# Pacing of the indirect scatter of token rows into expert slots in the MoE routing stage

A Trainium2 kernel in raw Bass, reviewed for correctness before it was run.

## The reference

~~~python
import numpy as np
import jax
import jax.numpy as jnp
def _softmax(x, axis=-1):
    return jax.nn.softmax(x, axis=axis)
def _gelu(x):
    return jax.nn.gelu(x, approximate=True)
def _silu(x):
    return jax.nn.silu(x)
def _sigmoid(x):
    return jax.nn.sigmoid(x)
def _layernorm(x, axis=-1, eps=1e-05):
    m = jnp.mean(x, axis=axis, keepdims=True)
    v = jnp.var(x, axis=axis, keepdims=True)
    return (x - m) / jnp.sqrt(v + eps)
def _scatter_add(tgt, idx, src, axis=0):
    return tgt.at[idx].add(src)
def _segment_sum(src, seg, n):
    return jax.ops.segment_sum(src, seg, n)
kernel_name = 'mk_sandwich_d2_jaxref_r8_ad774d'
def setup_inputs(seed: int=0):
    np.random.seed(seed)
    _w = jnp.asarray
    def _L0_attn_setup():
        import math
        import jax, jax.numpy as jnp
        import numpy as np
        def _alibi_slopes(n):
            def pow2_slopes(n):
                start = 2.0 ** (-2.0 ** (-(math.log2(n) - 3)))
                return [start * start ** i for i in range(n)]
            if math.log2(n).is_integer():
                return pow2_slopes(n)
            cp2 = 2 ** math.floor(math.log2(n))
            return pow2_slopes(cp2) + _alibi_slopes(2 * cp2)[0::2][:n - cp2]
        NUM_HEADS = 16
        key = jax.random.key(seed)
        ks = jax.random.split(key, 5)
        B, S, H = (2, 256, 256)
        return {'hidden_states': jax.random.normal(ks[0], (B, S, H), jnp.float32), 'w_qkv': jax.random.normal(ks[1], (H, 3 * H), jnp.float32) * H ** (-0.5), 'b_qkv': jax.random.normal(ks[2], (3 * H,), jnp.float32) * 0.02, 'w_proj': jax.random.normal(ks[3], (H, H), jnp.float32) * H ** (-0.5), 'b_proj': jax.random.normal(ks[4], (H,), jnp.float32) * 0.02}
    _L0_attn_in = _L0_attn_setup()
    def _L0_ffn_setup():
        import jax, jax.numpy as jnp
        import numpy as np
        B, T, D = (2, 128, 256)
        E, F, K = (64, 64, 4)
        S, HS = (2, 64 * 4)
        key = jax.random.key(seed)
        ks = jax.random.split(key, 9)
        s = 0.02
        f32 = jnp.float32
        return {'x': jax.random.normal(ks[0], (B, T, D), f32), 'router_w': jax.random.normal(ks[1], (D, E), f32) * s, 'router_bias': jnp.zeros((E,), f32), 'wg': jax.random.normal(ks[2], (E, D, F), f32) * s, 'wu': jax.random.normal(ks[3], (E, D, F), f32) * s, 'wd': jax.random.normal(ks[4], (E, F, D), f32) * s, 'swg': jax.random.normal(ks[5], (S, D, HS), f32) * s, 'swu': jax.random.normal(ks[6], (S, D, HS), f32) * s, 'swd': jax.random.normal(ks[7], (S, HS, D), f32) * s}
    _L0_ffn_in = _L0_ffn_setup()
    def _L1_attn_setup():
        import jax, jax.numpy as jnp
        import numpy as np
        B, L, DM = (2, 256, 256)
        EXPAND, D_STATE, D_CONV, H, CS = (2, 128, 4, 32, 32)
        D_INNER = EXPAND * DM
        HD = D_INNER // H
        N = D_STATE
        PROJ = 2 * D_INNER + 2 * H * N + H
        key = jax.random.key(seed)
        ks = jax.random.split(key, 8)
        x = jax.random.normal(ks[0], (B, L, DM), jnp.float32)
        W_in = jax.random.normal(ks[1], (PROJ, DM), jnp.float32) * 0.02
        conv_w = jax.random.normal(ks[2], (D_INNER, 1, D_CONV), jnp.float32) * 0.2
        conv_b = jnp.zeros((D_INNER,), jnp.float32)
        A_log = jnp.full((H,), jnp.log(2.0), jnp.float32)
        D_param = jnp.ones((D_INNER,), jnp.float32)
        dt_bias = jnp.zeros((H,), jnp.float32)
        W_out = jax.random.normal(ks[3], (DM, D_INNER), jnp.float32) * 0.02
        return {'x': x, 'W_in': W_in, 'conv_w': conv_w, 'conv_b': conv_b, 'A_log': A_log, 'D_param': D_param, 'dt_bias': dt_bias, 'W_out': W_out}
    _L1_attn_in = _L1_attn_setup()
    def _L1_ffn_setup():
        import jax, jax.numpy as jnp
        import numpy as np
        key = jax.random.key(seed)
        k1, k2, k3, k4, k5 = jax.random.split(key, 5)
        B, L, H, N = (2, 256, 256, 1024)
        x = jax.random.normal(k1, (B, L, H), dtype=jnp.float32)
        W0 = jax.random.normal(k2, (N, H), dtype=jnp.float32) * (1.0 / np.sqrt(H))
        bias0 = jax.random.normal(k3, (N,), dtype=jnp.float32) * 0.02
        W1 = jax.random.normal(k4, (H, N), dtype=jnp.float32) * (1.0 / np.sqrt(N))
        bias1 = jax.random.normal(k5, (H,), dtype=jnp.float32) * 0.02
        return {'x': x, 'W0': W0, 'bias0': bias0, 'W1': W1, 'bias1': bias1}
    _L1_ffn_in = _L1_ffn_setup()
    _d = {'L0_attn_hidden_states': _L0_attn_in['hidden_states'], 'L0_attn_w_qkv': _L0_attn_in['w_qkv'], 'L0_attn_b_qkv': _L0_attn_in['b_qkv'], 'L0_attn_w_proj': _L0_attn_in['w_proj'], 'L0_attn_b_proj': _L0_attn_in['b_proj'], 'L0_ffn_router_w': _L0_ffn_in['router_w'], 'L0_ffn_router_bias': _L0_ffn_in['router_bias'], 'L0_ffn_wg': _L0_ffn_in['wg'], 'L0_ffn_wu': _L0_ffn_in['wu'], 'L0_ffn_wd': _L0_ffn_in['wd'], 'L0_ffn_swg': _L0_ffn_in['swg'], 'L0_ffn_swu': _L0_ffn_in['swu'], 'L0_ffn_swd': _L0_ffn_in['swd'], 'L1_attn_W_in': _L1_attn_in['W_in'], 'L1_attn_conv_w': _L1_attn_in['conv_w'], 'L1_attn_conv_b': _L1_attn_in['conv_b'], 'L1_attn_A_log': _L1_attn_in['A_log'], 'L1_attn_D_param': _L1_attn_in['D_param'], 'L1_attn_dt_bias': _L1_attn_in['dt_bias'], 'L1_attn_W_out': _L1_attn_in['W_out'], 'L1_ffn_W0': _L1_ffn_in['W0'], 'L1_ffn_bias0': _L1_ffn_in['bias0'], 'L1_ffn_W1': _L1_ffn_in['W1'], 'L1_ffn_bias1': _L1_ffn_in['bias1']}
    _x0 = _d['L0_attn_hidden_states']
    _d['L0_attn_hidden_states'] = jax.random.normal(jax.random.fold_in(jax.random.key(seed), 1), (8, 256, 256), dtype=_x0.dtype)
    del _x0
    return _d
def reference(L0_attn_hidden_states, L0_attn_w_qkv, L0_attn_b_qkv, L0_attn_w_proj, L0_attn_b_proj, L0_ffn_router_w, L0_ffn_router_bias, L0_ffn_wg, L0_ffn_wu, L0_ffn_wd, L0_ffn_swg, L0_ffn_swu, L0_ffn_swd, L1_attn_W_in, L1_attn_conv_w, L1_attn_conv_b, L1_attn_A_log, L1_attn_D_param, L1_attn_dt_bias, L1_attn_W_out, L1_ffn_W0, L1_ffn_bias0, L1_ffn_W1, L1_ffn_bias1):
    def _L0_attn_ref(hidden_states, w_qkv, b_qkv, w_proj, b_proj):
        import math
        import jax, jax.numpy as jnp
        import numpy as np
        def _alibi_slopes(n):
            def pow2_slopes(n):
                start = 2.0 ** (-2.0 ** (-(math.log2(n) - 3)))
                return [start * start ** i for i in range(n)]
            if math.log2(n).is_integer():
                return pow2_slopes(n)
            cp2 = 2 ** math.floor(math.log2(n))
            return pow2_slopes(cp2) + _alibi_slopes(2 * cp2)[0::2][:n - cp2]
        NUM_HEADS = 16
        B, S, H = hidden_states.shape
        nh = NUM_HEADS
        hd = H // nh
        scale = 1.0 / hd
        qkv = hidden_states @ w_qkv + b_qkv
        q, k, v = jnp.split(qkv, 3, axis=-1)
        q = q.reshape(B, S, nh, hd)
        k = k.reshape(B, S, nh, hd)
        v = v.reshape(B, S, nh, hd)
        scores = jnp.einsum('bqhd,bkhd->bhqk', q, k) * scale
        slopes = jnp.asarray(_alibi_slopes(nh), dtype=scores.dtype)
        pos = jnp.arange(S)
        rel = (pos[None, :] - pos[:, None]).astype(scores.dtype)
        bias = slopes[:, None, None] * rel[None, :, :]
        causal = pos[None, :] <= pos[:, None]
        scores = jnp.where(causal[None, None], scores + bias[None], jnp.finfo(scores.dtype).min)
        attn = jax.nn.softmax(scores, axis=-1)
        out = jnp.einsum('bhqk,bkhd->bqhd', attn, v).reshape(B, S, H)
        return out @ w_proj + b_proj
    def _L0_ffn_ref(x, router_w, router_bias, wg, wu, wd, swg, swu, swd):
        import jax, jax.numpy as jnp
        import numpy as np
        B, T, D = (2, 128, 256)
        E, F, K = (64, 64, 4)
        S, HS = (2, 64 * 4)
        b, t, d = x.shape
        flat = x.reshape(b * t, d)
        n = flat.shape[0]
        logits = flat @ router_w
        scores = jax.nn.softmax(logits, axis=-1)
        _, topk_idx = jax.lax.top_k(logits + router_bias, K)
        topk_scores = jnp.take_along_axis(scores, topk_idx, axis=-1)
        topk_scores = topk_scores / topk_scores.sum(axis=-1, keepdims=True)
        comb = jnp.zeros((n, E), dtype=flat.dtype).at[jnp.arange(n)[:, None], topk_idx].set(topk_scores)
        g = jax.nn.silu(jnp.einsum('nd,edf->nef', flat, wg))
        u = jnp.einsum('nd,edf->nef', flat, wu)
        routed = jnp.einsum('ne,nef,efd->nd', comb, g * u, wd)
        sg = jax.nn.silu(jnp.einsum('nd,sdh->nsh', flat, swg))
        su = jnp.einsum('nd,sdh->nsh', flat, swu)
        shared = jnp.einsum('nsh,shd->nd', sg * su, swd)
        return (routed + shared).reshape(b, t, d)
    def _L1_attn_ref(x, W_in, conv_w, conv_b, A_log, D_param, dt_bias, W_out):
        import jax, jax.numpy as jnp
        import numpy as np
        B, L, DM = (2, 256, 256)
        EXPAND, D_STATE, D_CONV, H, CS = (2, 128, 4, 32, 32)
        D_INNER = EXPAND * DM
        HD = D_INNER // H
        N = D_STATE
        PROJ = 2 * D_INNER + 2 * H * N + H
        b, l, _ = x.shape
        proj = x @ W_in.T
        val, gate, Bp, Cp, dt = jnp.split(proj, [D_INNER, 2 * D_INNER, 2 * D_INNER + H * N, 2 * D_INNER + 2 * H * N], axis=-1)
        vc = jax.lax.conv_general_dilated(val.transpose(0, 2, 1), conv_w, (1,), [(D_CONV - 1, 0)], dimension_numbers=('NCH', 'OIH', 'NCH'), feature_group_count=D_INNER)
        val = jax.nn.silu(vc.transpose(0, 2, 1) + conv_b)
        val = val.reshape(b, l, H, HD)
        Bp = Bp.reshape(b, l, H, N)
        Cp = Cp.reshape(b, l, H, N)
        dt = jax.nn.softplus(dt + dt_bias)
        ld = dt * -jnp.exp(A_log)
        nC = l // CS
        mask = jnp.tril(jnp.ones((CS, CS), bool))
        Dh = D_param.reshape(1, H, 1, HD)
        def chunk(h, inp):
            val_c, B_c, C_c, ld_c = inp
            cum = jnp.cumsum(ld_c, axis=1)
            cumh = cum.transpose(0, 2, 1)
            diff = jnp.where(mask, cumh[:, :, :, None] - cumh[:, :, None, :], -jnp.inf)
            CB = jnp.einsum('blhn,bmhn->bhlm', C_c, B_c)
            M = CB * jnp.exp(diff)
            val_ch = val_c.transpose(0, 2, 1, 3)
            Y = M @ val_ch + jnp.einsum('blhn,bhdn,blh->bhld', C_c, h, jnp.exp(cum)) + Dh * val_ch
            last = cum[:, -1, :]
            h_new = jnp.exp(last)[:, :, None, None] * h + jnp.einsum('blhd,blhn,blh->bhdn', val_c, B_c, jnp.exp(last[:, None, :] - cum))
            return (h_new, Y)
        inps = tuple((jnp.moveaxis(a.reshape(b, nC, CS, *a.shape[2:]), 1, 0) for a in (val, Bp, Cp, ld)))
        h0 = jnp.zeros((b, H, HD, N), jnp.float32)
        _, Ys = jax.lax.scan(chunk, h0, inps)
        Y = Ys.transpose(1, 0, 3, 2, 4).reshape(b, l, D_INNER)
        Y = Y * jax.nn.silu(gate)
        return Y @ W_out.T
    def _L1_ffn_ref(x, W0, bias0, W1, bias1):
        import jax, jax.numpy as jnp
        import numpy as np
        B, L, H = x.shape
        X = x.reshape(-1, H).astype(jnp.float16)
        D = jnp.dot(X.astype(jnp.float32), W0.T) + bias0
        D = jax.nn.gelu(D, approximate=False).astype(jnp.float16)
        E = jnp.dot(D.astype(jnp.float32), W1.T) + bias1
        return E.astype(jnp.float16).reshape(B, L, H)
    x = L0_attn_hidden_states
    x = x + _layernorm(_L0_attn_ref(_layernorm(x, axis=-1), L0_attn_w_qkv, L0_attn_b_qkv, L0_attn_w_proj, L0_attn_b_proj), axis=-1)
    x = x + _layernorm(_L0_ffn_ref(_layernorm(x, axis=-1), L0_ffn_router_w, L0_ffn_router_bias, L0_ffn_wg, L0_ffn_wu, L0_ffn_wd, L0_ffn_swg, L0_ffn_swu, L0_ffn_swd), axis=-1)
    x = x + _layernorm(_L1_attn_ref(_layernorm(x, axis=-1), L1_attn_W_in, L1_attn_conv_w, L1_attn_conv_b, L1_attn_A_log, L1_attn_D_param, L1_attn_dt_bias, L1_attn_W_out), axis=-1)
    x = x + _layernorm(_L1_ffn_ref(_layernorm(x, axis=-1), L1_ffn_W0, L1_ffn_bias0, L1_ffn_W1, L1_ffn_bias1), axis=-1)
    return x
_drawn_inputs = setup_inputs
def setup_inputs(seed=0):
    import zlib
    import numpy as np
    out = dict(_drawn_inputs(seed))
    spreads = {'L0_ffn_router_bias': (0.0, 0.1),
     'L1_attn_conv_b': (0.0, 0.1),
     'L1_attn_A_log': (0.6931471824645996, 0.59),
     'L1_attn_D_param': (1.0, 0.2),
     'L1_attn_dt_bias': (0.0, 0.753)}
    factors = {'L1_ffn_bias0': 6.191, 'L1_ffn_bias1': 4.331}
    for name, (base, spread) in spreads.items():
        noise = np.random.default_rng([zlib.crc32(name.encode()), seed]).standard_normal(out[name].shape)
        drawn = base * np.exp(spread * noise) if base else spread * noise
        out[name] = jnp.asarray(drawn.astype(out[name].dtype))
    for name, factor in factors.items():
        out[name] = (out[name] * factor).astype(out[name].dtype)
    return out
~~~

## The kernel before

This version passed the check below.

Parts that the change does not touch are left out, as marked.

~~~python
from contextlib import ExitStack
import concourse.bass as bass
from concourse import mybir
F32 = mybir.dt.float32
F32R = mybir.dt.float32r
BF16 = mybir.dt.bfloat16
F16 = mybir.dt.float16
ALU = mybir.AluOpType
ACT = mybir.ActivationFunctionType
AX = mybir.AxisListType
P = 128
D = 256
KD = D // P
B, S = 8, 256
NT = B * S // P
TOK = B * S
EPS = 1e-5
NH, HD = 16, 16
FE, TOPK = 64, 4
BIG = 3.0e38
SH, SHD, SN = 32, 16, 128
DI = SH * SHD
NC = DI // P
CHUNK = 512
NCH = TOK // CHUNK
TPC = CHUNK // P
FH = 1024
NFH = FH // P
BANKS = (range(100, 150), range(150, 200))
KEPT = range(200, 240)
class Chip:
# ... lines 32 to 34 left out
    def next_stage(self):
        self.bank = 1 - self.bank
        for sem in self.held[self.bank]:
            self.nc.release_semaphore(sem)
# ... lines 39 to 43 left out
    def sem(self, name):
        self.count += 1
        held = self.held[self.bank]
        held.append(self.nc.alloc_semaphore(f"{name}_{self.count}", num=BANKS[self.bank][len(held)]))
        return held[-1]
    def kept_sem(self, name):
        self.kept += 1
        return self.nc.alloc_semaphore(f"{name}_{self.kept}", num=KEPT[self.kept - 1])
    def memory(self, ctx):
        def sb(name, shape, dt=F32):
            self.count += 1
            return ctx.enter_context(self.nc.sbuf_tensor(f"{name}_{self.count}", shape, dt))
        def pb(name, shape):
            self.count += 1
            return ctx.enter_context(self.nc.psum_tensor(f"{name}_{self.count}", shape, F32))
# ... lines 59 to 75 left out
PAIRS = ((0, 2), (1, 1), (2, 0), (0, 1), (1, 0), (0, 0))
RUNS = (((0, 3, 0), (0, 3, 0)), ((3, 5, 0), (3, 5, 1)), ((5, 6, 0), (5, 6, 2)))
PARTS = 3
ALIBI = len(PAIRS) * HD
SHIFT = ALIBI + PARTS
STACK = SHIFT + PARTS
VW = 2 * HD
FRONT = NT // NCH
FSEQS = FRONT // 2
def stage_front(chip, x, xh, xl, ident, vpad, qk_dram, stack, consts, ins):
    nc = chip.nc
    chip.next_stage()
    NB = 2 * KD
    STEPS = NCH * NB
    PARTBUFS = 3
# ... lines 91 to 327 left out
HALF = NH // 2
UNITS = 2 * B
QUADS = 4
HEADS = [2 * g + odd for odd in range(2) for g in range(QUADS)]
ROOM = 6
LEAD = 2
FIRST_UNITS = 4
HELD = 2 * HALF
S_BANKS, T_BANKS = 3, 2
AT_BLOCK, AT_ADD = 1, 4
SECOND = 5
LAST_ADD = (UNITS + 2) * HALF + AT_ADD
NORMS = 2
OF_Y, OF_X = range(NORMS)
WBLK = 3 * D
SHARED = 4
NE = 64
RAWS = 1 + SHARED
FIRST_RAW = 1
# ... lines 347 to 370 left out
FILLS = {u: 1 for u in range(4, UNITS - 2)}
FILLS.update({UNITS - 2: 3, UNITS - 1: 3})
def stage_attention(chip, vpad, qk_dram, stack, consts, router, y, ident, blank, fill, xs_clear, ins):
    nc = chip.nc
    chip.next_stage()
    STEPS = UNITS * HALF
    LOADS = 2 * len(RUNS)
# ... lines 378 to 483 left out
                    u, h = head(n)
                    if n % HALF == 0:
                        pe.wait_ge(shift_loaded[u % 2], (u // 2 + 1) * PARTS * 16)
                    if n >= T_BANKS:
                        pe.wait_ge(exped, n - T_BANKS + 1)
                    q, k = (stack[:, u % ROOM, side, h, :] for side in range(2))
                    dst = pst[n % T_BANKS]
                    nc.tensor.matmul(dst[:, 0:S], k[:, 0:P], q, start=True, stop=False, skip_group_check=True)
                    nc.tensor.matmul(dst[:, 0:P], identb[:], mask[:], start=False, stop=True,
                                     skip_group_check=True)
                    nc.tensor.matmul(dst[:, S:3 * P], k[:, P:S], q[:, P:S], start=True, stop=False,
                                     skip_group_check=True)
                    nc.tensor.matmul(dst[:, S:3 * P], identb[:], mask[:], start=False, stop=True,
                                     skip_group_check=True).then_inc(turned, 1)
                def values(u):
                    seq, k = u // 2, u % 2
                    pe.wait_ge(exped, (u + 1) * HALF)
                    if u >= 2:
                        pe.wait_ge(normed, u - 1)
                    for odd in range(2):
                        for m, (lo, col) in enumerate(((0, 0), (P, S))):
                            for side in range(2):
                                for g in range(QUADS):
                                    h = k * HALF + 2 * g + odd
                                    left_side = (vpad[:, 2 * seq + m, h * VW:(h + 1) * VW], ones[:, odd, :])[side]
                                    last = nc.tensor.matmul(
                                        po[u % 2][g * VW:(g + 1) * VW, side, lo:S], left_side,
                                        probT[:, (u * HALF + odd * QUADS + g) % HELD, col:col + S - lo],
                                        start=(not odd and m == 0 and side == 0), stop=(odd == 1 and m == 1),
                                        skip_group_check=True)
                    last.then_inc(pv_done, 1)
                def turn(u):
                    pe.wait_ge(maxed, (u + 1) * HALF)
                    if u:
                        pe.wait_ge(shift_out, u)
                    if u > SECOND:
                        pe.wait_ge(y_ready, (u - SECOND + 1) // 2)
                    nc.tensor.transpose(misc[0:2 * HALF, 0:P], highest[:, u % 2, :, :].rearrange("p j t -> p (j t)"),
                                        ident[:]).then_inc(max_turned, 1)
                def project(seq):
                    pe.wait_ge(normed, 2 * seq + 2)
                    pe.wait_ge(shift_out, min(2 * seq + SECOND + 1, UNITS))
                    if seq:
                        pe.wait_ge(y_ready, seq)
                    for t in range(2):
                        for k in range(KD):
                            last = nc.tensor.matmul(misc[:, t * D:(t + 1) * D], oT[:, seq % 2, k, t * P:(t + 1) * P],
                                                    wproj[:, k, :], start=(k == 0), stop=(k == KD - 1),
                                                    skip_group_check=True)
                    last.then_inc(projected, 1)
                for i in range(-LEAD * HALF, LAST_ADD):
                    n = i + LEAD * HALF
                    if n < STEPS:
                        scores(n)
                    if 0 <= i < STEPS:
                        scores_turned(i)
                    if n % HALF == AT_BLOCK and 0 < n // HALF <= UNITS:
                        turn(n // HALF - 1)
                    if i % HALF == AT_BLOCK:
                        u = i // HALF - 1
                        if 0 <= u < UNITS:
                            values(u)
                        if u >= 3 and u % 2:
                            project((u - 3) // 2)
            @block.scalar
            def _(act):
                def hand_over(u):
                    act.wait_ge(max_turned, u + 1)
                    if u:
                        act.wait_ge(max_split, u)
                    nc.scalar.activation(shift[:], misc[0:2 * HALF, 0:P], ACT.Copy, scale=-1.0).then_inc(shift_out, 1)
                def weigh(n):
                    act.wait_ge(turned, n + 1)
                    if n >= HELD:
                        act.wait_ge(pv_done, n // HALF - 1)
                    nc.scalar.activation(probT[:, n % HELD, :], pst[n % T_BANKS][:, 0:3 * P], ACT.Exp
                                         ).then_inc(exped, 1)
                def high(r):
                    act.wait_ge(raw_loaded, (r + 1) * 16)
                    src, dst, _ = raw_parts(r)
                    nc.scalar.activation(dst, src, ACT.Copy).then_inc(raw_high, 1)
                for i in range(-LEAD * HALF, STEPS + HALF):
                    n = i + LEAD * HALF
                    if 0 <= i < STEPS:
                        weigh(i)
                    if n % HALF == AT_BLOCK and 0 < n // HALF <= UNITS:
                        hand_over(n // HALF - 1)
                    if i % HALF == AT_BLOCK and FIRST_RAW <= i // HALF < FIRST_RAW + RAWS:
                        high(i // HALF - FIRST_RAW)
            @block.vector
            def _(dve):
                def maxima(n):
                    u, j = n // HALF, HEADS[n % HALF]
                    dve.wait_ge(scored, n + 1)
                    if n % HALF == 0 and u >= 2:
                        dve.wait_ge(max_turned, u - 1)
                    form = dict(scale=1.0, scalar=-BIG, op0=ALU.add, op1=ALU.max)
                    src, dst = ps[n % S_BANKS], masked[:, n % 2, :]
                    if n >= 2:
                        dve.wait_ge(maxed, n - 1)
                    nc.vector.tensor_tensor_reduce(dst[:, 0:P], src[:, 0:P], reach[:, P:2 * P],
                                                   accum_out=highest[:, u % 2, j, 0:1], **form)
                    nc.vector.tensor_tensor_reduce(dst[:, P:3 * P], src[:, P:3 * P], reach[:],
                                                   accum_out=highest[:, u % 2, j, 1:2], **form).then_inc(maxed, 1)
                def invert(u, half):
                    if half == 0:
                        dve.wait_ge(pv_done, u + 1)
                        if u:
                            dve.wait_ge(normed, u)
                    cols = slice(half * P, (half + 1) * P)
                    nc.vector.reciprocal(rinv[:, cols], po[u % 2][:, 1, cols]).then_inc(inverted, 1)
                def normalise(u):
                    dve.wait_ge(inverted, 2 * u + 2)
                    nc.vector.tensor_tensor(oT[:, u // 2 % 2, u % 2, :], po[u % 2][:, 0, :], rinv[:],
                                            ALU.mult).then_inc(normed, 1)
                def add(seq):
                    dve.wait_ge(projected, seq + 1)
                    nc.vector.tensor_tensor(y[:, 2 * seq:2 * seq + 2, :], misc[:].rearrange("p (t n) -> p t n", n=D),
                                            bproj[:].unsqueeze(1).broadcast_to([P, 2, D]), ALU.add
                                            ).then_inc(y_ready, 1)
                def low(r):
                    dve.wait_ge(raw_high, r + 1)
                    src, high, dst = raw_parts(r)
                    nc.vector.tensor_tensor(dst, src, high.bitcast(F32), ALU.subtract).then_inc(raw_low, 1)
                dve.wait_ge(loaded, 6 * 16)
                for i in range(-LEAD * HALF, LAST_ADD + 1):
                    n = i + LEAD * HALF
                    if n < STEPS:
                        maxima(n)
                    u = i // HALF - 2
                    if i % HALF == AT_BLOCK and 0 <= u < UNITS:
                        for half in range(2):
                            invert(u, half)
                        normalise(u)
                    if i % HALF == AT_BLOCK + 1 and FIRST_RAW <= i // HALF < FIRST_RAW + RAWS:
                        low(i // HALF - FIRST_RAW)
                    if i % HALF == AT_ADD and u >= 2 and u % 2 == 0:
                        add(u // 2 - 1)
OVER = NE
PARTIES = 2
N_SEEN, N_OVER, N_LIMIT, N_BASE = range(4)
NORM_ORDER = [(OF_Y, 0), (OF_Y, 1), (OF_X, 0), (OF_X, 1), (OF_Y, 2), (OF_Y, 3), (OF_X, 2), (OF_X, 3)]
LATE = 2
NOW = NCH - LATE
LATE_STEPS = SHARED * LATE
SLOT_TILES = NE + OVER
SLOT_ROWS = SLOT_TILES * P
BLANK = 8
BLANKS = SLOT_TILES // BLANK
QUAD = 4
SWIRL = 1
NQ = SLOT_TILES // QUAD
COPIES = 3 * QUAD
DEEP = 3
AHEAD = 4
WEXP = D + P
U32 = mybir.dt.uint32
I32 = mybir.dt.int32
def stage_moe(chip, begun, router, spare, x, xh, xl, y, ident, xs, ys, t, ins):
    with ExitStack() as same:
        sb, _ = chip.memory(same)
        ahead = {"xg": sb("xg", [P, DEEP, QUAD, D])}
        ahead["rest"] = sb("rest", [P, (NT - DEEP * QUAD) * D])
        ahead["weights"] = sb("weights", [P, NE, WEXP])
    ahead["x_loaded"] = [chip.kept_sem("x_loaded") for _ in range(DEEP)]
    ahead["w_loaded"] = [chip.kept_sem("w_ahead") for _ in range(AHEAD)]
    with ExitStack() as room:
        sb, _ = chip.memory(room)
        rows = sb("rows", [P, NT, D])
        sb("held", [P, AHEAD * QUAD, WEXP])
        stage_route(chip, x, rows, xh, xl, y, ident, xs, t, ahead, router, ins)
    begun.close()
    with ExitStack() as room:
        sb, _ = chip.memory(room)
        sb("taken", [P, NT * D + NE * WEXP])
        stage_slots(chip, spare, ident, xs, ys, ahead, t, ins)
def quad_rows(dram, g):
    return dram[g * QUAD * P:(g + 1) * QUAD * P, :].rearrange("(p s) d -> p s d", s=QUAD)
def load_quad(sp, xs, ahead, g):
    sp.dma_start(ahead["xg"][:, g % DEEP, :, :], quad_rows(xs, g)).then_inc(ahead["x_loaded"][g % DEEP], 16)
def load_experts(sp, ahead, ins, q, done):
    sp.dma_start(ahead["weights"][:, q * QUAD:(q + 1) * QUAD, :], ins["expert_quads"][q, :, :, :]).then_inc(done, 16)
def stage_route(chip, x, rows, xh, xl, y, ident, xs, t, ahead, router, ins):
    nc = chip.nc
    chip.next_stage()
    TB = 8
    STEPS = SHARED * NOW
    slots, share, owner = t["slots"], t["share"], t["owner"]
    wh, wl, bias, sums, places, sh, sl = (router[n] for n in ("wh", "wl", "bias", "sums", "places", "sh", "sl"))
    with ExitStack() as ctx:
        sb, pb = chip.memory(ctx)
        logit = sb("logit", [P, NT, NE])
        ranked = sb("ranked", [P, NT, NE + TOPK])
        best = sb("best", [P, NT, 8])
        left = sb("left", [P, NT, NE + TOPK])
        chosen = sb("chosen", [P, NT, NE], BF16)
        expd = sb("expd", [P, NT, NE])
        moved = sb("moved", [P, NT, NE])
        place = sb("place", [P, NT, NE])
        last4 = sb("last4", [P, NT, 8])
        top = sb("top", [P, NT])
        total = sb("total", [P, NT])
        inv = sb("inv", [P, NT])
        count_i = sb("count_i", [P, NE], I32)
        tiles_i = sb("tiles_i", [P, NE], I32)
        scan = sb("scan", [P, 2, 2 * NE])
        table = sb("table", [P, PARTIES + 1, 4, NE])
        row = sb("row", [P, 6, NE])
        until = sb("until", [P, PARTIES, NE])
        norms = {name: sb("norm_" + name, [P, NORMS, NT] + tail)
                 for name, tail in (("stats", [6]), ("moments", [2]), ("negmean", []), ("var", []), ("rstd", []),
                                    ("shift", []))}
        norms["power"] = sb("power", [P, TPC])
        before = sb("before", [P, PARTIES, NE])
        own = sb("own", [P, 2])
        own_i = sb("own_i", [P, 2], I32)
        spot = sb("spot", [P, 3, NT, TOPK], U32)
        gate = sb("gate", [P, 2, CHUNK])
        prod = sb("prod", [P, 2, CHUNK])
        hh = sb("hh", [P, 2, CHUNK], F32R)
        hl = sb("hl", [P, 2, CHUNK], F32R)
        ps = [pb(f"ranks{n}", [P, TB, NE]) for n in range(2)]
        pn = pb("counts", [P, CHUNK])
        pg = [pb(f"pg{n}", [P, CHUNK]) for n in range(2)]
        pu = pb("pu", [P, CHUNK])
        acc = [pb(f"acc{n}", [P, 2, D]) for n in range(2)]
        turned = [acc[0][:], acc[1][:], pg[0][:].rearrange("p (k l) -> p k l", l=S)]
        logits = [bank[:, 0:TPC * NE].rearrange("p (i e) -> p i e", e=NE) for bank in (pu, pg[1])]
        chain, pool_link = chip.sem("router_chain"), chip.sem("pool_link")
        var_ready, rstd_ready, y_scaled = chip.sem("var_ready"), chip.sem("rstd_ready"), chip.sem("y_scaled")
        xn_ready, xn_turned = chip.sem("xn_ready"), chip.sem("xn_turned")
        hi_ready, lo_ready, logits_out = chip.sem("hi_ready"), chip.sem("lo_ready"), chip.sem("logits_out")
        logits_done = chip.sem("logits_done")
        shifted, exp_done = chip.sem("shifted"), chip.sem("exp_done")
        chosen_done, ranks_done = chip.sem("chosen_done"), chip.sem("ranks_done")
        owner_found, owner_turned, owner_out = (chip.sem(n) for n in ("owner_found", "owner_turned", "owner_out"))
        slots_ready, scattered = chip.sem("slots_ready"), chip.kept_sem("scattered")
        gate_done, up_done, silu_done = chip.sem("gate_done"), chip.sem("up_done"), chip.sem("silu_done")
        prod_done, hi_done, lo_done = chip.sem("prod_done"), chip.sem("hi_done"), chip.sem("lo_done")
        down_done, y_out = chip.sem("down_done"), chip.sem("y_out")
        def tiles(g):
            return slice(g * TPC, (g + 1) * TPC)
        def normed(kind, g):
            return NORM_ORDER.index((kind, g)) + 1
        with nc.Block() as block:
            @block.sync
            def _(sp):
                for q in range(AHEAD):
                    load_experts(sp, ahead, ins, q, ahead["w_loaded"][q])
                sp.wait_ge(scattered, NT * TOPK * 16)
                for g in range(DEEP):
                    load_quad(sp, xs, ahead, g)
            @block.gpsimd
            def _(pool):
                chip.clear_old()
                link = linker(pool, pool_link)
                link(nc.gpsimd.memset(norms["power"][:], -0.5))
                for kind, g in NORM_ORDER:
                    pool.wait_ge(var_ready, normed(kind, g))
                    spread(nc, link, norms, kind, range(g * TPC, (g + 1) * TPC)).then_inc(rstd_ready, 1)
                for g in range(NCH):
                    pool.wait_ge(slots_ready, g + 1)
                    for i in range(g * TPC, (g + 1) * TPC):
                        for k in range(TOPK):
                            nc.gpsimd.indirect_dma_start(
                                out=xs[:, :], out_offset=bass.IndirectOffsetOnAxis(slots[:, i, k:k + 1], 0),
                                in_=rows[:, i, :], in_offset=None).then_inc(scattered, 16)
            @block.tensor
            def _(pe):
                def turn(g):
                    for b in (2 * g, 2 * g + 1):
                        pe.wait_ge(xn_ready, b + 1)
                        if b >= len(turned):
                            pe.wait_ge(lo_ready, b - len(turned) + 1)
                        for n in range(2):
                            for k in range(KD):
                                last = nc.tensor.transpose(turned[b % len(turned)][:, k, n * P:(n + 1) * P],
                                                           rows[:, 2 * b + n, k * P:(k + 1) * P], ident[:])
                        last.then_inc(xn_turned, 1)
                parts = [(a, w, k) for k in range(KD) for a, w in ((xh, wh), (xh, wl), (xl, wh))]
                def score(g):
                    if g >= 2:
                        pe.wait_ge(logits_out, g - 1)
                    for i in range(TPC):
                        if i % 2 == 0:
                            pe.wait_ge(lo_ready, 2 * g + i // 2 + 1)
                        t0 = (g * TPC + i) * P
                        for m, (a, w, k) in enumerate(parts):
                            last = nc.tensor.matmul(logits[g % 2][:, i, :], a[:, k, t0:t0 + P], w[:, k, :],
                                                    start=(m == 0), stop=(m == len(parts) - 1))
                    last.then_inc(logits_done, 1)
                def count(g):
                    n = g * TPC // TB
                    for j in range(g * TPC, (g + 1) * TPC):
                        nc.tensor.matmul(pn[:, n * NE:(n + 1) * NE], sums[:, 1, :], chosen[:, j, :],
                                         start=(j == n * TB), stop=(j == (n + 1) * TB - 1), skip_group_check=True)
                def rank(g):
                    n = g * TPC // TB
                    at = g * TPC % TB
                    last = nc.tensor.matmul(ps[n][:, at:at + TPC, :], sums[:, 0, :], chosen[:, tiles(g), :],
                                            start=(at == 0), stop=False, skip_group_check=True)
                    for j in range(g * TPC, (g + 1) * TPC):
                        to = j + 1 - n * TB
                        if to < TB:
                            last = nc.tensor.matmul(ps[n][:, to:, :], sums[:, 1, :],
                                                    chosen[:, j:j + 1, :].broadcast_to([P, TB - to, NE]),
                                                    start=False, stop=(to == TB - 1), skip_group_check=True)
                    if at:
                        last.then_inc(ranks_done, 1)
                def place_chunk(g):
                    pe.wait_ge(chosen_done, g + 1)
                    count(g)
                    rank(g)
                turn(0)
                turn(1)
                score(0)
                score(1)
                turn(2)
                place_chunk(0)
                place_chunk(1)
                turn(3)
                score(2)
                score(3)
                place_chunk(2)
                place_chunk(3)
                pe.wait_ge(logits_out, NCH)
                def hidden(bank, s, col, c, done):
                    tok = bass.ts(c, CHUNK)
                    terms = [(w, a, k) for k in range(KD) for w, a in ((sh, xh), (sh, xl), (sl, xh))]
                    for m, (w, a, k) in enumerate(terms):
                        last = nc.tensor.matmul(bank[:], w[:, s, col + k * P:col + (k + 1) * P], a[:, k, tok],
                                                start=(m == 0), stop=(m == len(terms) - 1))
                    last.then_inc(done, 1)
                def down(c, s):
                    pe.wait_ge(lo_done, c * SHARED + (s + 1))
                    if s == 0:
                        after(pe, y_out, c)
                    for i in range(TPC):
                        for m, (a, w) in enumerate(((hh, sh), (hh, sl), (hl, sh))):
                            last = nc.tensor.matmul(acc[i // 2][:, i % 2, :], a[:, s % 2, i * P:(i + 1) * P],
                                                    w[:, s, 2 * D:3 * D], start=(s == 0 and m == 0 and i % 2 == 0),
                                                    stop=(s == SHARED - 1 and m == 2), skip_group_check=True)
                    last.then_inc(down_done, 1)
                def body(c):
                    first = isinstance(c, int) and c == 0
                    for s in range(SHARED):
                        if not (first and s < 2):
                            pe.wait_ge(silu_done, c * SHARED + (s - 1))
                        hidden(pg[s % 2], s, 0, c, gate_done)
                        after(pe, prod_done, c * SHARED + s)
                        hidden(pu, s, D, c, up_done)
                        if s:
                            down(c, s - 1)
                        elif not first:
                            down(c - 1, SHARED - 1)
                repeat(pe, NOW, body)
                pe.wait_ge(owner_found, 1)
                nc.tensor.matmul(pn[0:1, 2 * P:3 * P], own[:, 0:1], ident[:], start=True, stop=True,
                                 skip_group_check=True).then_inc(owner_turned, 1)
                down(NOW - 1, SHARED - 1)
            @block.scalar
            def _(act):
                def scaled(dst, src, kind, i):
                    return normal(nc, norms, dst, src, kind, i)
                def high_part(b):
                    act.wait_ge(xn_turned, b + 1)
                    nc.scalar.activation(xh[:, :, b * S:(b + 1) * S], turned[b % len(turned)],
                                         ACT.Copy).then_inc(hi_ready, 1)
                def scale_y(g):
                    act.wait_ge(rstd_ready, normed(OF_Y, g))
                    for i in range(g * TPC, (g + 1) * TPC):
                        last = scaled(y[:, i, :], y[:, i, :], OF_Y, i)
                    last.then_inc(y_scaled, 1)
                def fill_rows(g):
                    act.wait_ge(rstd_ready, normed(OF_X, g))
                    for b in (2 * g, 2 * g + 1):
                        scaled(rows[:, 2 * b, :], x[:, 2 * b, :], OF_X, 2 * b)
                        scaled(rows[:, 2 * b + 1, :], x[:, 2 * b + 1, :], OF_X, 2 * b + 1).then_inc(xn_ready, 1)
                def high_parts(g):
                    for b in (2 * g, 2 * g + 1):
                        high_part(b)
                scale_y(0)
                scale_y(1)
                fill_rows(0)
                high_parts(0)
                fill_rows(1)
                scale_y(2)
                high_parts(1)
                scale_y(3)
                fill_rows(2)
                high_parts(2)
                fill_rows(3)
                high_parts(3)
                def take(c):
                    act.wait_ge(down_done, (c + 1) * SHARED)
                    for n in range(2):
                        last = nc.scalar.activation(y[:, c * TPC + 2 * n:c * TPC + 2 * n + 2, :], acc[n][:], ACT.Copy)
                    last.then_inc(y_out, 1)
                for n in range(STEPS):
                    act.wait_ge(gate_done, n + 1)
                    if n >= 2:
                        act.wait_ge(prod_done, n - 1)
                    nc.scalar.activation(gate[:, n % 2, :], pg[n % 2][:], ACT.Silu).then_inc(silu_done, 1)
                    act.wait_ge(prod_done, n + 1)
                    if n >= 2:
                        act.wait_ge(down_done, n - 1)
                    nc.scalar.activation(hh[:, n % 2, :], prod[:, n % 2, :], ACT.Copy).then_inc(hi_done, 1)
                    if n == 1:
                        act.wait_ge(shifted, 1)
                        nc.scalar.activation(flat(expd[:]), flat(logit[:]), ACT.Exp).then_inc(exp_done, 1)
                    if n % SHARED == 0 and n:
                        take(n // SHARED - 1)
                take(NOW - 1)
            @block.vector
            def _(dve):
                link = linker(dve, chain)
                def statistics(src, kind, g):
                    for i in range(g * TPC, (g + 1) * TPC):
                        last = nc.vector.bn_stats(norms["stats"][:, kind, i, :], src[:, i, :])
                    link(last)
# ... lines 904 to 956 left out
                def find_slots(g):
# ... lines 958 to 972 left out
                    spots = [spot[:, n, part, :] for n in range(3)]
                    link(nc.vector.tensor_scalar(slots[:, part, :], last4[:, part, 0:TOPK], -1.0, None, ALU.add))
                    link(nc.vector.tensor_scalar(spots[1], slots[:, part, :], 7, SWIRL, ALU.logical_shift_right,
                                                 ALU.logical_shift_left))
# ... lines 977 to 1044 left out
                for n in range(3, STEPS):
                    step(n)
                    k = n - 3
                    if k < TOPK:
                        link(nc.vector.tensor_tensor(moved[:], place[:],
                                                     last4[:, :, k:k + 1].broadcast_to([P, NT, NE]), ALU.is_equal))
# ... lines 1051 to 1206 left out
TAPS = 4
CB_IN = 2 * NC + 1
BLOCKS = [b for v in range(NC) for b in (v, NC + v)] + [2 * NC]
LAST_BLOCKS = [2 * NC] + list(range(2 * NC))
BACK = 2 * TPC
SCALE_AT = 6
BETWEEN = 6
MID_KINDS = 2
def stage_mid(chip, x, y, xh, xl, ys, moe, t, ident, ins):
# ... lines 1216 to 1220 left out
    with ExitStack() as ctx:
        sb, pb = chip.memory(ctx)
        back = sb("back", [P, BACK, TOPK, D])
        stats = sb("stats", [P, MID_KINDS, NT, 6])
        small = sb("small", [P, 5, TPC])
# ... lines 1226 to 1252 left out
        LAST = NCH - 1
# ... lines 1254 to 1271 left out
        CONSTS = 4
        CONVS = NC * (TAPS - 1)
# ... lines 1274 to 1281 left out
        with nc.Block() as block:
# ... lines 1283 to 1306 left out
            def _(pool):
                chip.clear_old()
                link = linker(pool, pool_link)
                def fetch(i):
                    if i >= BACK:
                        pool.wait_ge(added, ((i - BACK) // 2 + 1) * 2 * TOPK)
                    for k in range(TOPK):
                        nc.gpsimd.indirect_dma_start(
                            out=back[:, i % BACK, k, :], out_offset=None, in_=ys[:, :],
# ... lines 1316 to 1558 left out
            def _(dve):
                link = linker(dve, chain)
                def combine_two(i):
                    for j in (i, i + 1):
                        dve.wait_ge(fetched[j % BACK], (j // BACK + 1) * TOPK * 16)
                    for k in range(TOPK):
                        for j in (i, i + 1):
                            if k:
                                dve.wait_ge(added, i * TOPK + 2 * k + j - i - 1)
                            nc.vector.scalar_tensor_tensor(y[:, j, :], back[:, j % BACK, k, :],
                                                           share[:, j, k:k + 1], y[:, j, :], ALU.mult,
                                                           ALU.add).then_inc(added, 1)
                def combine(g):
                    if g == NOW:
                        dve.wait_ge(l_out, LATE)
                    for i in range(g * TPC, (g + 1) * TPC, 2):
                        combine_two(i)
                    dve.wait_ge(added, (g + 1) * TPC * TOPK)
                def split(s):
                    dve.wait_ge(s_half, s + 1)
# ... lines 1579 to 1640 left out
                combine_two(2)
                dve.wait_ge(added, TPC * TOPK)
                late_step(5)
                statistics(y, OF_Y, 0)
# ... lines 1645 to 1671 left out
def stage_ssm(chip, x, xh, xl, y, ys, moe, ident, ins):
    with ExitStack() as outer:
# ... lines 1674 to 1679 left out
        t = {
# ... lines 1681 to 1684 left out
            "cum": chip.nc.dram_tensor("ssm_cum", (SH, TOK), F32).ap(),
            "gate": chip.nc.dram_tensor("ssm_gate", (NC, P, TOK), F32).ap(),
            "valT": chip.nc.dram_tensor("ssm_val", (NC, P, TOK), F32).ap(),
            "x": chip.nc.dram_tensor("ssm_x", (P, NT, D), F32).ap(),
# ... lines 1689 to 1707 left out
GROUPS = 4
PER = 2 * GROUPS
ORDER = [2 * g + odd for odd in range(2) for g in range(GROUPS)]
BLK_STEPS = NCH * PER
HEAD_STEPS = NC * BLK_STEPS
BPC = CHUNK // S
KEEP = GROUPS + 2
CUMS = 5
EARLY = SH // 2
NEXT_W = PER - 2
JOINT = 3
# ... lines 1719 to 1725 left out
def stage_ssm_heads(chip, x, xh, xl, y, t, shared, ins):
# ... lines 1727 to 1732 left out
    WCOL = 2 * KD * P
# ... lines 1734 to 2081 left out
BACK_KINDS = 3
LN_Y, LN_X, LN_END = range(BACK_KINDS)
def stage_back(chip, t, x, y, xh, ident, shared, ins):
# ... lines 2085 to 2087 left out
    WCOL = 2 * D
    DEEP_HID = 4
    PAIRS_C = TPC // 2
# ... lines 2091 to 2329 left out
def program(nc, io):
    with ExitStack() as mem:
        chip = Chip(nc)
        x = mem.enter_context(nc.sbuf_tensor("x", [P, NT, D], F32))
        y = mem.enter_context(nc.sbuf_tensor("y", [P, NT, D], F32))
        ident = mem.enter_context(nc.sbuf_tensor("ident", [P, P], F32))
        xs = nc.dram_tensor("slots_in", (SLOT_ROWS, D), F32).ap()
        ys = nc.dram_tensor("slots_out", (SLOT_ROWS, D), F32).ap()
        xs_clear = chip.kept_sem("xs_clear")
        sb, _ = chip.memory(mem)
        moe = {
            "slots": sb("slots", [P, NT, TOPK], U32),
            "share": sb("share", [P, NT, TOPK]),
            "owner": sb("owner", [1, P], I32),
        }
# ... lines 2345 to 2347 left out
        with ExitStack() as att:
# ... lines 2349 to 2360 left out
            qk_dram = nc.dram_tensor("qk_parts", (2, KD, B, PARTS, P, S), BF16).ap()
# ... lines 2362 to 2366 left out
            router = {name: begun.enter_context(nc.sbuf_tensor("router_" + name, shape, dt, side="right"))
# ... lines 2368 to 2372 left out
            with nc.sbuf_tensor("blank", [P, BLANK, D], F32, side="right") as blank:
# ... lines 2374 to 2457 left out
def kernel(**inputs):
# ... lines 2459 to 2464 left out
    for name, v in arrays.items():
        io[name] = nc.dram_tensor(f"in_{name}", v.shape, mybir.dt.from_np(v.dtype), kind="ExternalInput").ap()
    io["out"] = nc.dram_tensor("result", (P, NT, D), mybir.dt.from_np(np.dtype("float32")),
# ... lines 2468 to 2473 left out
~~~

## The change

The routing stage scatters each normalised token row into its expert slots with 64 indirect DMAs from the GpSimd queue, one per tile and choice. The change limits how many of these scatters are outstanding. Before issuing scatter n, the queue waits until the completion semaphore `scattered` shows that all but one of the earlier scatters are done, so that at most `IN_FLIGHT = 2` run together. The sync engine still waits for the full count before it loads the slots.

~~~diff
--- before.py
+++ after.py
@@ -635,8 +635,9 @@
 NQ = SLOT_TILES // QUAD
 COPIES = 3 * QUAD
 DEEP = 3
 AHEAD = 4
+IN_FLIGHT = 2
 WEXP = D + P
 U32 = mybir.dt.uint32
 I32 = mybir.dt.int32
 def stage_moe(chip, begun, router, spare, x, xh, xl, y, ident, xs, ys, t, ins):
@@ -744,8 +745,10 @@
                 for g in range(NCH):
                     pool.wait_ge(slots_ready, g + 1)
                     for i in range(g * TPC, (g + 1) * TPC):
                         for k in range(TOPK):
+                            if i * TOPK + k >= IN_FLIGHT:
+                                pool.wait_ge(scattered, (i * TOPK + k - IN_FLIGHT + 1) * 16)
                             nc.gpsimd.indirect_dma_start(
                                 out=xs[:, :], out_offset=bass.IndirectOffsetOnAxis(slots[:, i, k:k + 1], 0),
                                 in_=rows[:, i, :], in_offset=None).then_inc(scattered, 16)
             @block.tensor
~~~

## The check

The check is the build for the chip, then a run in the instruction-level simulator with its race detector on. The run must end, and the outputs must be finite and agree with the reference within bounds. The ways it can end:

A. it passes
B. a data race: two accesses to the same memory (SBUF, PSUM or DRAM) that nothing orders, a PSUM bank conflict among them
C. a semaphore race: a wait that different increments can meet, or an increment or clear that is not ordered with a wait and can change what the wait sees
D. deadlock or hang: instructions wait on each other for ever, whether the build finds the cycle, the simulator stops, or the run times out
E. NaN or inf turns up in an output or on the way
F. wrong values: finite, but they differ from the reference by more than the check allows
G. a read of memory that was never written or still holds another tile's data, or an access out of bounds
H. the build refuses the kernel: no space, an operand or instruction that the hardware rules do not allow, or a check of the builder such as low-precision accumulation
I. the chip stops the program with an error

## The review, before the run

The change adds one constant and one wait on the GpSimd queue. Data, shapes and arithmetic stay as in the version that passed, so the risk lies in semaphore `scattered` and in the progress of the queue.

**Counts.** Scatter n = `i * TOPK + k` runs from 0 to 63 (NT = 16, TOPK = 4). Each adds 16, for a total of 1024. The sync engine's `sp.wait_ge(scattered, NT * TOPK * 16)` asks for 1024, the whole sum, and only all 64 completions can meet it. That wait is unchanged and safe.

**Progress.** The new wait before scatter n asks for (n − 1)·16 when n·16 has already been issued. For n = 2 it asks for 16 with 32 pending, and for n = 63 it asks for 992 with 1008 pending. The threshold never exceeds what has been issued. The DMAs depend on no later GpSimd instruction, because `slots_ready` was waited for before each group. The norm work (`spread`, `rstd_ready`) precedes all scatters in the queue. No deadlock appears.

**Initial value.** `scattered` comes from `kept_sem`, so it has its own number in `KEPT`, outside the banks that `chip.clear_old()` handles. No clear was added.

**What each new wait proves.** This is the doubtful place.
- Before scatter 2, scatters 0 and 1 are both outstanding on the same semaphore and nothing orders their completions. The wait for 16 can be met by scatter 0, by scatter 1, or by part of each.
- If the wait passes on part of each, scatter 2 is issued. The wait for 32 can then be met by 1 and 2 while 0 is still running.
- The same holds for all 62 new waits. The semaphore is always awaited one DMA short of its issued total, so the wait never names a definite set of completions.

The Trainium skill, "DMA: Bandwidth & Descriptors", says that DMAs on one queue are not ordered in completion. It also says that two in flight on one semaphore can fill each other's count, and it advises one semaphore per in-flight slot.

The rest of the kernel keeps that rule. `w_loaded` has `AHEAD` semaphores, `x_loaded` is indexed by `g % DEEP`, and `fetched[j % BACK]` is awaited for all `TOPK * 16` of its round. Where several DMAs share a semaphore in the code shown, the wait is for all that were issued, as in `6 * 16` on `loaded`. The new wait is the exception.

**Does data hang on it?** No. No buffer is reused on the strength of the new wait. `rows` and `slots` are only read by the scatters, and `xs` is read after the full count. A wrong choice of completion would corrupt nothing, so a data race or wrong values are unlikely. A detector that judges the wait itself would still object, because different increments can satisfy it. With `IN_FLIGHT = 1` the threshold would be n·16, the whole issued sum, and the ambiguity would vanish.

**Checked and found safe.**
- Writes to `xs`: same destinations and the same mutual order or tighter order than before. The added waits can only add order.
- `rows[:, i, :]` is complete before its scatter by the chain that passed before, through `slots_ready`.
- `xs_clear` and the blanking of the slots are untouched.
- Space, dtypes and PSUM are unchanged. The builder has one more ordinary semaphore wait per scatter.
- Numerics are unchanged, and no new memory is read.

The place that deserves the least trust is `pool.wait_ge(scattered, (i * TOPK + k - IN_FLIGHT + 1) * 16)`. The one way it passes is that the detector treats completions on one GpSimd queue as ordered, or ignores waits that guard no data.

A 0.18, B 0.03, C 0.74, D 0.02, E 0.005, F 0.01, G 0.005, H 0.005, I 0.005

Forecast: C

## The result

The version failed with a semaphore race.

~~~text
SemaphoreRace: Pool (I-4016) waits for semaphore $217 scattered_18 >= 16, which can be met by Pool (I-4010) (incremented it to 16) and also by Pool (I-4013) (incremented it to 32): on hardware the wait may pass after either.
~~~

## The repair

A later version passed the same check. Against the failing version:

~~~diff
--- before.py
+++ after.py
@@ -712,51 +712,53 @@
         logits = [bank[:, 0:TPC * NE].rearrange("p (i e) -> p i e", e=NE) for bank in (pu, pg[1])]
         chain, pool_link = chip.sem("router_chain"), chip.sem("pool_link")
         var_ready, rstd_ready, y_scaled = chip.sem("var_ready"), chip.sem("rstd_ready"), chip.sem("y_scaled")
         xn_ready, xn_turned = chip.sem("xn_ready"), chip.sem("xn_turned")
         hi_ready, lo_ready, logits_out = chip.sem("hi_ready"), chip.sem("lo_ready"), chip.sem("logits_out")
         logits_done = chip.sem("logits_done")
         shifted, exp_done = chip.sem("shifted"), chip.sem("exp_done")
         chosen_done, ranks_done = chip.sem("chosen_done"), chip.sem("ranks_done")
         owner_found, owner_turned, owner_out = (chip.sem(n) for n in ("owner_found", "owner_turned", "owner_out"))
-        slots_ready, scattered = chip.sem("slots_ready"), chip.kept_sem("scattered")
+        slots_ready, scattered = chip.sem("slots_ready"), [chip.kept_sem("scattered") for _ in range(IN_FLIGHT)]
         gate_done, up_done, silu_done = chip.sem("gate_done"), chip.sem("up_done"), chip.sem("silu_done")
         prod_done, hi_done, lo_done = chip.sem("prod_done"), chip.sem("hi_done"), chip.sem("lo_done")
         down_done, y_out = chip.sem("down_done"), chip.sem("y_out")
         def tiles(g):
             return slice(g * TPC, (g + 1) * TPC)
         def normed(kind, g):
             return NORM_ORDER.index((kind, g)) + 1
         with nc.Block() as block:
             @block.sync
             def _(sp):
                 for q in range(AHEAD):
                     load_experts(sp, ahead, ins, q, ahead["w_loaded"][q])
-                sp.wait_ge(scattered, NT * TOPK * 16)
+                for done in scattered:
+                    sp.wait_ge(done, NT * TOPK // IN_FLIGHT * 16)
                 for g in range(DEEP):
                     load_quad(sp, xs, ahead, g)
             @block.gpsimd
             def _(pool):
                 chip.clear_old()
                 link = linker(pool, pool_link)
                 link(nc.gpsimd.memset(norms["power"][:], -0.5))
                 for kind, g in NORM_ORDER:
                     pool.wait_ge(var_ready, normed(kind, g))
                     spread(nc, link, norms, kind, range(g * TPC, (g + 1) * TPC)).then_inc(rstd_ready, 1)
                 for g in range(NCH):
                     pool.wait_ge(slots_ready, g + 1)
                     for i in range(g * TPC, (g + 1) * TPC):
                         for k in range(TOPK):
-                            if i * TOPK + k >= IN_FLIGHT:
-                                pool.wait_ge(scattered, (i * TOPK + k - IN_FLIGHT + 1) * 16)
+                            n = i * TOPK + k
+                            if n >= IN_FLIGHT:
+                                pool.wait_ge(scattered[n % IN_FLIGHT], n // IN_FLIGHT * 16)
                             nc.gpsimd.indirect_dma_start(
                                 out=xs[:, :], out_offset=bass.IndirectOffsetOnAxis(slots[:, i, k:k + 1], 0),
-                                in_=rows[:, i, :], in_offset=None).then_inc(scattered, 16)
+                                in_=rows[:, i, :], in_offset=None).then_inc(scattered[n % IN_FLIGHT], 16)
             @block.tensor
             def _(pe):
                 def turn(g):
                     for b in (2 * g, 2 * g + 1):
                         pe.wait_ge(xn_ready, b + 1)
                         if b >= len(turned):
                             pe.wait_ge(lo_ready, b - len(turned) + 1)
                         for n in range(2):
                             for k in range(KD):
~~~

## Why

**The fault.** The change adds this wait in front of every scatter from the third on:

`pool.wait_ge(scattered, (i * TOPK + k - IN_FLIGHT + 1) * 16)`

All 64 scatters increment the same semaphore through `.then_inc(scattered, 16)`. Write n for `i * TOPK + k`. With `IN_FLIGHT = 2`, the wait before scatter n asks for (n − 1)·16, while n·16 has already been issued. The wait is always one DMA short of the issued sum, so the completions of different scatters can meet it.

**From the code to the message.** The threshold (n − 1)·16 equals 16 only at n = 2, so the refused wait is the first new one, in front of scatter 2. Scatters 0 and 1 have been issued by then, and neither has been waited for. In the simulated run one increment took the semaphore to 16 and the other took it to 32. Either value satisfies `>= 16`, and nothing orders the two completions, so the wait does not say which scatter is done. The name fits too: `kept_sem` takes `KEPT[self.kept - 1]`, and the eighteenth kept semaphore is number 217, which is `$217 scattered_18`.

The same arithmetic holds for the other 61 new waits. The message printed names only the first. The older wait, `sp.wait_ge(scattered, NT * TOPK * 16)`, asks for 1024, the whole sum. The version before the change passed with it.

**The repair.** Three edits work together:
- `scattered` becomes a list of `IN_FLIGHT` kept semaphores.
- Scatter n increments `scattered[n % IN_FLIGHT]`.
- The wait before scatter n becomes `pool.wait_ge(scattered[n % IN_FLIGHT], n // IN_FLIGHT * 16)`.

Before scatter 2, semaphore 0 has received only scatter 0, and the wait asks for 16, its whole sum. Before scatter 63, semaphore 1 has received scatters 1, 3, …, 61. That is 31 scatters or 496, and 63 // 2 · 16 is 496. Every wait now covers everything issued on its semaphore, so it names a definite set of completions. In particular it shows that scatter n − 2 is done.

The sync engine's edit is needed as well. Each semaphore now ends at 32·16 = 512, so the old wait for 1024 on one of them could never be met. The loop over `scattered` waits for 512 on both, which again covers all 64 scatters.

Naming `n` is only for readability. Nothing else in the repair is unrelated.

This is a cure. The limit of two is now exact: before scatter n, all scatters up to n − 2 have completed, and only n − 1 can still run. With the shared semaphore the count could be made up from parts of several scatters.

**Not settled.** The message does not say whether I-4016 is a separate wait or the scatter that carries it. No timing is shown, so the gain or cost of pacing is unknown. Setting `IN_FLIGHT = 1` in the failing version would make the threshold the whole issued sum; that was not run.

## On a chip

By the Trainium skill's "DMA: Bandwidth & Descriptors", a scatter issued from GpSimd adds its 16 in single steps from 16 engines that finish independently, so on a chip a wait could pass on parts of several scatters and let more than two run at once. By the code shown, the output would not suffer: no buffer is reused on these waits, and the sync engine issues its loads from `xs` after its wait for the full 1024. No chip run is shown.

## The review in hindsight

The review was right in letter and cause. The deciding step was to set each threshold against the sum already issued: "The semaphore is always awaited one DMA short of its issued total, so the wait never names a definite set of completions." It worked the case out at scatter 2, the very wait that the tool refused. Separating the data question ("No buffer is reused on the strength of the new wait") from the question about the wait kept it away from letters B and F.

There is one small gap. It noted that the count could be met by "part of each" scatter, but did not carry this on to the limit. With partial counts, more than two scatters can be outstanding, so the pacing itself is not guaranteed. The remark that `scattered` lies outside what `chip.clear_old()` handles rests on a body that is left out above; the forecast did not depend on it.

## What to carry to other kernels

When a change throttles DMAs with a running count on one semaphore, compare each wait with the sum issued by that point. If the threshold is below that sum and the pending completions are unordered, the wait does not tell which DMA has finished, even when no data depends on it. Give each in-flight slot its own semaphore, pick it by the index modulo the depth, and wait for that slot's whole issued sum. Then split the final wait as well, because each semaphore now ends at only its share of the total.
